# A change to a kernel

A Trainium2 kernel in Tile. Each change is traced through the code before it is run; then its result is given, and at the end why.

## The inputs

From the reference program:

~~~python
kernel_name = 'mk_gnn_preln_d2_gnn_r8_15b216'
~~~

The reference program's inputs, by name, type and shape:

~~~text
x: float32 [12500, 128]
src: int32 [400000]
dst: int32 [400000]
edge_attr_64: float32 [400000, 64]
edge_type_8: int32 [400000]
edge_weight1: float32 [400000, 1]
L0_gnn_We1: float32 [320, 32]
L0_gnn_be1: float32 [32]
L0_gnn_We2: float32 [32, 128]
L0_gnn_be2: float32 [128]
L0_gnn_Wn1: float32 [256, 64]
L0_gnn_bn1: float32 [64]
L0_gnn_Wn2: float32 [64, 128]
L0_gnn_bn2: float32 [128]
L1_gnn_W: float32 [8, 128, 128]
L1_gnn_b: float32 [8, 128]
~~~

## The kernel

This version passes the check below. Parts that the changes do not touch are left out, as marked.

~~~python
from contextlib import ExitStack
import concourse.bass as bass
import concourse.tile as tile
from concourse import mybir
from concourse.bass import ds
from concourse._compat import with_exitstack
F32 = mybir.dt.float32
F32R = mybir.dt.float32r
BF16 = mybir.dt.bfloat16
I32 = mybir.dt.int32
AF = mybir.ActivationFunctionType
OP = mybir.AluOpType
AX = mybir.AxisListType
ENG = mybir.EngineType
PSUM = bass.MemoryType.PSUM
DRAM = bass.MemoryType.DRAM
P = 128
D = 128
DE = 64
R = 8
N = 12500
E = 400000
EPS = 1e-5
NJ = -(-N // P)
NP = P * NJ
GJ = 7
CT = 8
CE = CT * P
SC = 3
ST = SC * CT
NT = -(-E // P)
NC = -(-E // CE)
NS = -(-NC // SC)
NSP = NS + NS % 2
NCP = NSP * SC
NTP = NCP * CT
CR = next(i for i in range(P, 0, -1) if NCP % i == 0)
CQ = NCP // CR
WB = 42
WR = 3 * WB
T0 = 12 * CT
NONE = 16384
LAG = 60
DONE = "done"
LEAST = [(N * s * SC * CE) // E - LAG for s in range(NS)]
@with_exitstack
def gnn_kernel(
    ctx: ExitStack,
    tc: tile.TileContext,
    x: bass.AP,
    src: bass.AP,
    dst_t: bass.AP,
    et: bass.AP,
    ew: bass.AP,
    dst_c: bass.AP,
# ... lines 56 to 61 left out
    wn1: bass.AP,
    bn1: bass.AP,
    wn2: bass.AP,
    bn2: bass.AP,
    w: bass.AP,
    b: bass.AP,
    eye: bass.AP,
    iota: bass.AP,
    nodes: bass.AP,
    least: bass.AP,
    out: bass.AP,
):
    nc = tc.nc
    block = nc.cur_bb
    queues = {}
    def traced():
        return len(block.bb.instructions)
    def in_order(start, *engines):
        for i in block.bb.instructions[start:]:
            if i.engine in engines:
                if i.engine in queues:
                    tc.add_manual_dep(
                        i, queues[i.engine].name,
                        mybir.DependencyInfo(mybir.DependencyClass.NoSync,
                                             mybir.DependencyReason.DATA), reason="in order")
                queues[i.engine] = i
    start = traced()
    const = ctx.enter_context(tc.tile_pool(name="const", bufs=1))
    dram = ctx.enter_context(tc.tile_pool(name="dram", bufs=1, space=DRAM))
    tab_a = dram.tile([NP, 32], F32, name="tab_a")
    tab_cb = dram.tile([NP * 3, 96], BF16, name="tab_cb")
    agg0_d = dram.tile([NP + P, D], F32, name="agg0_d")
    x1_d = dram.tile([NP + P, D], F32, name="x1_d")
    agg_d = dram.tile([NP + P, D], F32, name="agg_d")
    tab_h = dram.tile([NP + P, R * D], F32, name="tab_h")
    rel_d = dram.tile([NCP, CE], BF16, name="rel_d")
    ends_d = dram.tile([2, NCP], F32, name="ends_d")
    span_d = dram.tile([1, NSP], F32, name="span_d")
    ident = const.tile([P, P], F32, name="ident")
    w_node = const.tile([P, P], F32, name="w_node")
    eps_t = const.tile([P, 1], F32, name="eps_t")
    nc.vector.memset(eps_t, EPS)
    src0 = const.tile([P, T0], I32, name="src0")
    src_sb = const.tile([P, NTP], I32, name="src_sb")
    iota_f = const.tile([P, P], F32, name="iota_f")
    nid = const.tile([WR, 1], F32, name="nid")
    nid_b = const.tile([WR, CE], BF16, name="nid_b")
    w_ea = const.tile([P, 64], F32, name="w_ea")
    w_e2 = const.tile([P, 4, D], F32, name="w_e2")
    w_msg = const.tile([P, 64], F32, name="w_msg")
    w_n2 = const.tile([P, 2 * D], F32, name="w_n2")
    b_e1 = const.tile([P, 1], F32, name="b_e1")
    b_e2 = const.tile([P, 1], F32, name="b_e2")
    b_n1 = const.tile([P, 1], F32, name="b_n1")
    b_n2 = const.tile([P, D], F32, name="b_n2")
    w_f = const.tile([P, R * D], F32, name="w_f")
    b_f = const.tile([P, R * D], F32, name="b_f")
    ew_sb = const.tile([P, NTP], F32, name="ew_sb")
    hidx_sb = const.tile([P, NTP], I32, name="hidx_sb")
    rel_t = const.tile([P, NTP], F32, name="rel_t")
    rel_s = const.tile([P, NTP], F32, name="rel_s")
    cidx = const.tile([1, NCP], I32, name="cidx")
    span = const.tile([1, NSP], I32, name="span")
    reach = const.tile([1, NSP], I32, name="reach")
    bad = const.tile([1, 1], I32, name="bad")
    base = const.tile([P, NSP], F32, name="base")
    gpool = ctx.enter_context(tc.tile_pool(name="gather", bufs=1))
# ... lines 129 to 131 left out
    groups, g = [], 0
    while g < NJ:
        n = min(GJ if g else 4, NJ - g)
        groups.append((g, n))
        g += n
    def zero(zeros, table):
        rows = table.rearrange("(p j) d -> p j d", p=P)
        for g in range(0, NJ + 1, 4):
            n = min(4, NJ + 1 - g)
            nc.sync.dma_start(rows[:, g:g + n, :], zeros[:, :n, :])
            yield
    kept = tc.tile_pool(name="n0k", bufs=1)
    keep = kept.__enter__()
    with tc.tile_pool(name="n0", bufs=2) as pool, \
            tc.tile_pool(name="n0_ps", bufs=4, space=PSUM) as psum:
        warm = pool.tile([P, 1], F32, name="warm")
        nc.scalar.activation(warm, eps_t, AF.Sqrt)
        xs = []
        for i, (g, n) in enumerate(groups):
            xg = pool.tile([P, GJ, D], F32, name="xg", bufs=7)
# ... lines 152 to 159 left out
        acbs, xms, quads = [], [], []
        DVE_CENTRES = (0, len(groups) - 2, len(groups) - 1)
        def products():
            i, q, m, hT = quads.pop(0)
            (acb, rs), (g, n) = acbs[i], groups[i]
            pn = psum.tile([P, 4, P], F32, name="pn")
# ... lines 166 to 171 left out
            if q + m == n:
                at = pool.tile([P, GJ, 32], F32, name="at")
# ... lines 174 to 176 left out
        def turned(i):
            n = groups[i][1]
            for q in range(0, n, 4):
                m = min(4, n - q)
                pt = psum.tile([P, 4, P], F32, name="pt")
                for j in range(m):
                    nc.tensor.transpose(pt[:, j, :], xms[i][:, q + j, :], ident)
                hT = pool.tile([P, 4, P], F32, name="hT", bufs=4)
                nc.scalar.activation(hT[:, :m, :], pt[:, :m, :], AF.Relu)
                quads.append((i, q, m, hT))
                if len(quads) > 2:
                    products()
        for i, (xg, (g, n)) in enumerate(zip(xs, groups)):
            if i % 4 == 0:
                g0 = g
                st = pool.tile([P, 4 * GJ, 6], F32, name="st")
                rs = keep.tile([P, 4 * GJ], F32, name=f"rs{g}")
# ... lines 194 to 196 left out
            mean = pool.tile([P, GJ], F32, name="mean", bufs=4)
            nc.vector.tensor_add(mean[:, :n], st[:, k:k + n, 1], st[:, k:k + n, 4])
            nc.vector.tensor_scalar(mean[:, :n], mean[:, :n], 0.5, None, op0=OP.mult)
            xm = pool.tile([P, GJ, D], F32, name="xm", bufs=6)
# ... lines 201 to 203 left out
            if i % 4 == 3 or i == len(groups) - 1:
                m = k + n
                dm = pool.tile([P, 4 * GJ], F32, name="dm")
                nc.vector.tensor_sub(dm[:, :m], st[:, :m, 1], st[:, :m, 4])
                var = pool.tile([P, 4 * GJ], F32, name="var")
                nc.vector.tensor_add(var[:, :m], st[:, :m, 2], st[:, :m, 5])
                sq = pool.tile([P, 4 * GJ], F32, name="sq")
# ... lines 211 to 213 left out
                sd = pool.tile([P, 4 * GJ], F32, name="sd")
                nc.scalar.activation(sd[:, :m], var[:, :m], AF.Sqrt, bias=eps_t, scale=1.0 / D)
                nc.vector.reciprocal(rs[:, :m], sd[:, :m])
            acb = keep.tile([P, n, P], F32, name=f"acb{g}")
# ... lines 218 to 225 left out
    with tc.tile_pool(name="n1", bufs=2) as pool:
# ... lines 227 to 243 left out
        rows = pool.tile([CR, CQ, CE], I32, name="rows", bufs=1)
        nc.sync.dma_start(rows, dst_c.rearrange("(s c) e -> s c e", c=CQ))
        lo = pool.tile([CR, CQ], F32, name="lo", bufs=1)
        hi = pool.tile([CR, CQ], F32, name="hi", bufs=1)
        nc.vector.tensor_reduce(lo, rows, AX.X, OP.min)
        nc.sync.dma_start(ends_d[0:1, :].rearrange("o (s c) -> (o s) c", c=CQ), lo)
        rel = pool.tile([CR, CQ, CE], BF16, name="rel", bufs=1)
        nc.vector.tensor_sub(rel, rows, lo[:, :, None].to_broadcast([CR, CQ, CE]))
        nc.sync.dma_start(rel_d.rearrange("(s c) e -> s c e", c=CQ), rel)
        nc.vector.scalar_tensor_tensor(rows, rows, float(N), rows, op0=OP.is_lt, op1=OP.mult)
        nc.vector.tensor_reduce(hi, rows, AX.X, OP.max)
        nc.sync.dma_start(ends_d[1:2, :].rearrange("o (s c) -> (o s) c", c=CQ), hi)
        for (acb, rs), (g, n) in zip(acbs, groups):
            cb = pool.tile([P, GJ, 96], F32, name="cb")
            nc.vector.tensor_tensor(cb[:, :n, :], acb[:, :, 32:128],
                                    rs[:, :, None].to_broadcast([P, n, 96]), op=OP.mult)
            cs = pool.tile([P, GJ, 3, 96], BF16, name="cs")
            nc.scalar.copy(cs[:, :n, 0, :], cb[:, :n, :])
            nc.vector.tensor_sub(cb[:, :n, :], cb[:, :n, :], cs[:, :n, 0, :])
            nc.scalar.copy(cs[:, :n, 1, :], cb[:, :n, :])
            nc.vector.tensor_sub(cs[:, :n, 2, :], cb[:, :n, :], cs[:, :n, 1, :])
            nc.sync.dma_start(cb_g[:, g:g + n, :],
                              cs[:, :n, :, :].rearrange("p j q d -> p j (q d)"))
        los = pool.tile([1, NCP], F32, name="los", bufs=1)
        his = pool.tile([1, NCP], F32, name="his", bufs=1)
        nc.sync.dma_start(los, ends_d[0:1, :])
        nc.sync.dma_start(his, ends_d[1:2, :])
        slo = pool.tile([1, NSP], F32, name="slo", bufs=1)
        shi = pool.tile([1, NSP], F32, name="shi", bufs=1)
        nc.vector.tensor_scalar(cidx, los, 3.0, None, op0=OP.mult)
        nc.vector.tensor_reduce(slo, los.rearrange("o (s c) -> o s c", c=SC), AX.X, OP.min)
        nc.vector.tensor_reduce(shi, his.rearrange("o (s c) -> o s c", c=SC), AX.X, OP.max)
        nc.vector.tensor_copy(span, slo)
        nc.sync.dma_start(span_d, slo)
        nc.sync.dma_start(base, span_d.to_broadcast([P, NSP]))
        nc.sync.dma_start(rel_s.bitcast(I32), dst_s)
        nc.vector.tensor_sub(rel_s.rearrange("p (s t) -> p s t", t=ST),
                             rel_s.bitcast(I32).rearrange("p (s t) -> p s t", t=ST),
                             base[:, :, None].to_broadcast([P, NSP, ST]))
        nc.sync.dma_start(src_sb, src)
        zeros = pool.tile([P, 4, D], F32, name="zeros", bufs=1)
        nc.vector.memset(zeros, 0.0)
        for _ in zero(zeros, agg0_d):
            pass
        v1 = pool.tile([1, NCP], F32, name="v1", bufs=1)
        vs = pool.tile([1, 3], F32, name="vs", bufs=1)
        nc.vector.scalar_tensor_tensor(v1, his, 1.0 - WB, los, op0=OP.add, op1=OP.subtract)
        nc.vector.tensor_reduce(vs[:, 0:1], v1[:, :NC], AX.X, OP.max)
        v2 = pool.tile([1, NSP], F32, name="v2", bufs=1)
        nc.vector.tensor_sub(v2, shi, slo)
        nc.vector.tensor_scalar(reach, v2, 1.0, None, op0=OP.add)
        nc.vector.tensor_scalar(v2, v2, 1.0 - P, None, op0=OP.add)
        nc.vector.tensor_reduce(vs[:, 1:2], v2[:, :NS], AX.X, OP.max)
        v3 = pool.tile([1, NS], F32, name="v3", bufs=1)
        nc.sync.dma_start(v3, least)
        nc.vector.tensor_sub(v3, v3, slo[:, :NS])
        nc.vector.tensor_reduce(vs[:, 2:3], v3, AX.X, OP.max)
        vm = pool.tile([1, 1], F32, name="vm", bufs=1)
        nc.vector.tensor_reduce(vm, vs, AX.X, OP.max)
        nc.vector.tensor_scalar(bad, vm, 0.0, None, op0=OP.is_gt)
    kept.__exit__(None, None, None)
    in_order(start, ENG.SP)
    def gather_a(idx):
        gb = gpool.tile([P, CT, 32], F32, name="gb", bufs=16)
        for t in range(CT):
            nc.gpsimd.indirect_dma_start(
                out=gb[:, t, :], out_offset=None, in_=tab_a,
                in_offset=bass.IndirectOffsetOnAxis(ap=idx(t), axis=0))
        return gb
    class Edges:
        def __init__(self, pool, psum):
            self.pool, self.psum = pool, psum
        def load(self, c, row):
            self.eat = self.pool.tile([P, 512], F32, name="eat", bufs=5)
            nc.sync.dma_start(self.eat, ea[ds(c, 1), :, :].rearrange("o k e -> (o k) e"))
            self.win = self.pool.tile([WR, 96], BF16, name="win", bufs=8)
            nc.sync.dma_start(self.win, tab_cb[ds(row, WR), :])
        def load_rel(self, c):
            self.relb = self.pool.tile([WR, CE], BF16, name="relb", bufs=4)
            nc.sync.dma_start(self.relb, rel_d[c:c + 1, :].to_broadcast([WR, CE]))
        def ends_T(self):
            self.ohT = self.pool.tile([WR, CE], BF16, name="ohT", bufs=4)
            nc.vector.tensor_tensor(self.ohT, self.relb, nid_b, op=OP.is_equal)
        def ends_T_of(self, c, node):
            dstb = self.pool.tile([WR, CE], I32, name="dstb")
            nc.sync.dma_start(dstb, dst_c[ds(c, 1), :].to_broadcast([WR, CE]))
            self.ohT = self.pool.tile([WR, CE], BF16, name="ohT", bufs=4)
            nc.vector.tensor_scalar(self.ohT, dstb, node, None, op0=OP.is_equal)
        def first(self, gb):
            agT = self.pool.tile([P, 256], F32, name="agT", bufs=2)
            nc.vector.transpose(agT, gb.rearrange("p t f -> p (t f)"))
            pre = self.psum.tile([P, 256], F32, name="pre")
            for i in range(2):
                nc.tensor.matmul(pre[64 * i:64 * i + 64, :], w_ea,
                                 self.eat[:, 256 * i:256 * i + 256], start=True, stop=False)
            for a in range(4):
                nc.tensor.matmul(pre[32 * a:32 * a + 32, :], self.win[:, 64:96],
                                 self.ohT[:, 256 * a:256 * a + 256], start=False, stop=True)
            z = self.pool.tile([P, 256], F32, name="z", bufs=2)
            nc.vector.tensor_add(z, pre, agT)
            self.h1 = self.pool.tile([P, 256], F32, name="h1", bufs=2)
            nc.scalar.activation(self.h1, z, AF.Relu, bias=b_e1)
        def second(self):
            self.em = []
            for h in range(2):
                pm = self.psum.tile([P, 512], F32, name=f"pm{h}")
                for i in range(2):
                    a = 2 * h + i
                    nc.tensor.matmul(pm[:, 256 * i:256 * i + 256], w_e2[:, a, :], self.h1,
                                     start=True, stop=True)
                em = self.pool.tile([P, 512], F32, name=f"em{h}", bufs=2)
                nc.scalar.activation(em, pm, AF.Relu, bias=b_e2)
                self.em.append(em)
        def third(self):
            u = self.psum.tile([P, 512], F32, name="u")
            for h in range(2):
                nc.tensor.matmul(u[64 * h:64 * h + 64, :], self.win[:, 0:64],
                                 self.ohT[:, 512 * h:512 * h + 512], start=True, stop=False)
            for h in range(2):
                nc.tensor.matmul(u[64 * h:64 * h + 64, :], w_msg, self.em[h],
                                 start=False, stop=True)
            self.h2 = self.pool.tile([P, 512], F32, name="h2", bufs=2)
            nc.scalar.activation(self.h2, u, AF.Relu, bias=b_n1)
        def fourth(self):
            self.nm = self.pool.tile([P, CT, 2, D], F32R, name="nm", bufs=2)
            vs = []
            for k in range(2):
                pq = self.psum.tile([P, 4, D], F32, name=f"pq{k}")
                for i in range(2):
                    nc.tensor.matmul(pq[:, 2 * i:2 * i + 2, :],
                                     self.h2[:, P * (2 * k + i):P * (2 * k + i) + P], w_n2,
                                     start=True, stop=True)
                v = self.pool.tile([P, 4, D], F32, name="v", bufs=2)
                nc.vector.tensor_add(v, pq, b_n2[:, None, :].to_broadcast([P, 4, D]))
                nc.scalar.activation(self.nm[:, 4 * k:4 * k + 4, 0, :], v, AF.Relu)
                vs.append(v)
            for k, v in enumerate(vs):
                nm = self.nm[:, 4 * k:4 * k + 4, :, :]
                nc.vector.scalar_tensor_tensor(nm[:, :, 1, :], v, 0.0, nm[:, :, 0, :],
                                               op0=OP.max, op1=OP.subtract)
        def ends(self, rel):
            self.oh = self.pool.tile([P, CT, P], F32R, name="oh", bufs=2)
            nc.vector.tensor_tensor(self.oh, iota_f[:, None, :].to_broadcast([P, CT, P]),
                                    rel[:, :, None].to_broadcast([P, CT, P]), op=OP.is_equal)
        def fifth(self, acc, start, stop):
            for i in range(CT):
                nc.tensor.matmul(acc, self.oh[:, i, :],
                                 self.nm[:, i, :, :].rearrange("p q d -> p (q d)"),
                                 start=(start and i == 0), stop=(stop and i == CT - 1))
    def window0(pool, row, n):
        aw = pool.tile([P, D], F32, name="aw0", bufs=2)
        nc.sync.dma_start(aw[:n, :], agg0_d[ds(row, n), :])
        return aw
    def add0(pool, aw, acc, n):
        a2 = pool.tile([P, D], F32, name="a20", bufs=2)
        nc.vector.tensor_add(a2[:n, :], aw[:n, :], acc[:n, 0:D])
        nc.vector.tensor_add(a2[:n, :], a2[:n, :], acc[:n, D:2 * D])
        return a2
    def deviation(pool, xt):
        st = pool.tile([P, 6], F32, name="st1", bufs=3)
        nc.vector.bn_stats(st, xt)
        mv = pool.tile([P, 2], F32, name="mv1", bufs=3)
        nc.vector.bn_aggr(mv, st)
        sd = pool.tile([P, 1], F32, name="sd1", bufs=3)
        nc.scalar.activation(sd, mv[:, 1:2], AF.Sqrt, bias=eps_t)
        return mv, sd
    def normed(pool, xt, mv, sd):
        rs = pool.tile([P, 1], F32, name="rs1", bufs=3)
        nc.vector.reciprocal(rs, sd)
        t = pool.tile([P, D], F32, name="t1", bufs=3)
        nc.vector.tensor_scalar(t, xt, mv[:, 0:1], rs, op0=OP.subtract, op1=OP.mult)
        return t
    def plus_normed(pool, xt, mv, sd):
        x0 = pool.tile([P, D], F32, name="x0", bufs=3)
        nc.vector.scalar_tensor_tensor(x0, normed(pool, xt, mv, sd), 0.0, xt,
                                       op0=OP.max, op1=OP.add)
        return x0
    def rows_h(pool, psum, row, x0, aw, banks):
        x1 = pool.tile([P, D], F32, name="x1", bufs=3)
        nc.vector.tensor_add(x1, x0, aw)
        nc.sync.dma_start(x1_d[ds(row, P), :], x1)
        nc.sync.dma_start(out[ds(row, P), :], x1)
        mv, sd = deviation(pool, x1)
        yield
        t = normed(pool, x1, mv, sd)
        yield
        pt = psum.tile([P, 512], F32, name=banks[0])
        nc.tensor.transpose(pt[:, 0:P], t, ident)
        hT = pool.tile([P, P], F32, name="hT1", bufs=3)
        nc.scalar.activation(hT, pt[:, 0:P], AF.Relu)
        ht = pool.tile([P, R * D], F32, name="ht1", bufs=3)
        phs = [None, None]
        for k in range(3):
            yield
            if k:
                cols = slice(512 * (k - 1), 512 * k)
                nc.vector.tensor_add(ht[:, cols], phs[k - 1], b_f[:, cols])
                nc.sync.dma_start(tab_h[ds(row, P), cols], ht[:, cols])
            if k < 2:
                phs[k] = psum.tile([P, 512], F32, name=banks[1 + k])
                nc.tensor.matmul(phs[k], hT, w_f[:, 512 * k:512 * k + 512], start=True, stop=True)
    def table_h(pool, psum, row, banks=("ph", "ph", "ph")):
        xt = pool.tile([P, D], F32, name="xt", bufs=3)
        nc.sync.dma_start(xt, x[ds(row, P), :])
        aw = pool.tile([P, D], F32, name="aw1")
        nc.sync.dma_start(aw, agg0_d[ds(row, P), :])
        yield
        mv, sd = deviation(pool, xt)
        yield
        x0 = plus_normed(pool, xt, mv, sd)
        yield from rows_h(pool, psum, row, x0, aw, banks)
    with tc.tile_pool(name="e0", bufs=2) as pool, \
            tc.tile_pool(name="e0_ps", bufs=1, space=PSUM) as psum:
        start = traced()
        chunks, accs, work = {}, {}, []
        waiting = []
        active = []
        begun = 0
        def tables(upto):
            first = begun + len(waiting)
            waiting.extend(range(first, upto))
        def start_one(banks=("ph", "ph", "ph")):
            nonlocal begun
            active.append([table_h(pool, psum, waiting.pop(0) * P, banks), 0])
            begun += 1
            go_on(active[-1])
        def go_on(one):
            one[1] += 1
            if next(one[0], DONE) is DONE:
                active.remove(one)
        def node_steps():
            for one in list(active):
                go_on(one)
            if waiting and (not active or active[-1][1] > (3 if len(waiting) > 1 else 4)):
                start_one()
        def load(c):
            e = Edges(pool, psum)
            row = nc.values_load(cidx[0:1, c:c + 1], engines=[ENG.SP], min_val=0,
                                 max_val=3 * (N - 1),
                                 skip_runtime_bounds_check_because="a chunk's least dst is a node")
            e.load_rel(c)
            e.load(c, nc.s_assert_within(
                row, 0, 3 * (NP - WB), skip_runtime_bounds_check_because="WB < NP - N"))
            chunks[c] = e
        def prepare():
            zeros = pool.tile([P, 4, D], F32, name="zeros", bufs=1)
            nc.vector.memset(zeros, 0.0)
            nc.sync.dma_start(w_f.rearrange("i (r o) -> i r o", r=R), w.rearrange("r i o -> i r o"))
            nc.sync.dma_start(b_f, b.to_broadcast([P, R * D]))
            yield
            nc.sync.dma_start(hidx_sb, et)
            yield
            nc.sync.dma_start(rel_t.bitcast(I32), dst_t)
            yield
            nc.sync.dma_start(ew_sb, ew)
            nc.vector.scalar_tensor_tensor(hidx_sb, src_sb, float(R), hidx_sb,
                                           op0=OP.mult, op1=OP.add)
            yield
            nc.vector.tensor_sub(rel_t.rearrange("p (s t) -> p s t", t=ST),
                                 rel_t.bitcast(I32).rearrange("p (s t) -> p s t", t=ST),
                                 base[:, :, None].to_broadcast([P, NSP, ST]))
            nc.sync.dma_start(x1_d[NP:NP + P, :], zeros[:, 0, :])
            yield from zero(zeros, agg_d)
        def sum_up(c):
            s, k = divmod(c, SC)
            if k == 0:
                row = nc.values_load(
                    span[0:1, s:s + 1], engines=[ENG.SP], min_val=0, max_val=N - 1,
                    skip_runtime_bounds_check_because="a span's least dst is a node")
                x0 = None
                if s == NS - 1:
                    xt = pool.tile([P, D], F32, name="xt", bufs=3)
                    nc.sync.dma_start(xt, x[ds(row, P), :])
                    x0 = plus_normed(pool, xt, *deviation(pool, xt))
                accs[s] = row, window0(pool, row, P), x0, psum.tile([P, 2 * D], F32, name="acc")
            row, aw, x0, acc = accs[s]
            stop = k == SC - 1 or c == NC - 1
            chunks.pop(c).fifth(acc, k == 0, stop)
            if not stop:
                return
            a2 = add0(pool, aw, acc, P)
            if s < NS - 1:
                nc.sync.dma_start(agg0_d[ds(row, P), :], a2)
                tables(NJ if s == NS - 2 else max(0, LEAST[s + 1] // P))
            else:
                active.insert(0, [rows_h(pool, psum, row, x0, a2, ("pre", "pq0", "pq1")), 0])
                while active:
                    for one in list(active):
                        go_on(one)
        def fourth(c):
            chunks[c].fourth()
        def ends_T(c):
            if c < NC:
                chunks[c].ends_T()
        prepared = prepare()
        AHEAD = 3
        for i in range(-AHEAD, NC + 1):
            if 0 <= i + AHEAD < NC:
                load(i + AHEAD)
            if i < 0:
                continue
            new, old = i < NC, 0 < i
            if i == 0:
                ends_T(0)
            if i == NC - 1:
                fourth(i - 1)
                sum_up(i - 1)
                old = False
                while active or len(waiting) > 2:
                    if not active:
                        start_one()
                    go_on(active[0])
                spare = [("ph", "pm0", "pm1"), ("u", "ph", "u")]
                while waiting:
                    start_one(spare.pop(0))
            if new:
                gb = gather_a(lambda t: (src0 if i * CT < T0 else src_sb)[
                    :, i * CT + t:i * CT + t + 1])
                chunks[i].first(gb)
            if old:
                fourth(i - 1)
            if new:
                chunks[i].second()
                ends_T(i + 1)
                chunks[i].ends(rel_s[:, i * CT:(i + 1) * CT])
            if i == NC - 1:
                for one in active:
                    while one[1] < 4:
                        go_on(one)
            if old:
                sum_up(i - 1)
            if new:
                chunks[i].third()
            if i < NC - 1:
                node_steps()
            if i > 4:
                next(prepared, None)
        in_order(start, ENG.SP, ENG.DVE, ENG.Activation, ENG.PE)
    tab_hr = tab_h[0:NP, :].rearrange("n (r o) -> (n r) o", r=R)
    def gather_h(pool, idx):
        hg = pool.tile([P, D], F32, name="hg", bufs=24)
        nc.gpsimd.indirect_dma_start(
            out=hg, out_offset=None, in_=tab_hr,
            in_offset=bass.IndirectOffsetOnAxis(ap=idx, axis=0))
        return hg
    def sums(pool, iota_p, acc, hg, rel, ew_t, start, stop):
        oh = pool.tile([P, P], F32, name="oh1", bufs=4)
        nc.vector.tensor_scalar(oh, iota_p, rel, ew_t, op0=OP.is_equal, op1=OP.mult)
        nc.tensor.matmul(acc, oh, hg, start=start, stop=stop)
    def add_out(pool, acc, row):
        aw = pool.tile([P, D], F32, name="aw")
        nc.sync.dma_start(aw, agg_d[ds(row, P), :])
        xw = pool.tile([P, D], F32, name="xw1")
        nc.sync.dma_start(xw, x1_d[ds(row, P), :])
        a2 = pool.tile([P, D], F32, name="a2")
        nc.vector.tensor_add(a2, aw, acc)
        nc.sync.dma_start(agg_d[ds(row, P), :], a2)
        o = pool.tile([P, D], F32, name="o")
        nc.vector.scalar_tensor_tensor(o, a2, 0.0, xw, op0=OP.max, op1=OP.add)
        nc.sync.dma_start(out[ds(row, P), :], o)
    with tc.tile_pool(name="e1", bufs=2) as pool, \
            tc.tile_pool(name="e1_io", bufs=1, space=PSUM) as iop, \
            tc.tile_pool(name="e1_acc", bufs=2, space=PSUM) as accp:
        iota_p = iop.tile([P, P], F32, name="iota_p")
        nc.scalar.copy(iota_p, iota_f)
        for s in range(NS):
            row = nc.values_load(
                span[0:1, s:s + 1], engines=[ENG.SP], min_val=0, max_val=N - 1,
                skip_runtime_bounds_check_because="a span's least dst is a node")
            acc = accp.tile([P, D], F32, name="acc1")
            t1 = min(NT, (s + 1) * ST)
            for t in range(s * ST, t1):
                hg = gather_h(pool, hidx_sb[:, t:t + 1])
                sums(pool, iota_p, acc, hg, rel_t[:, t:t + 1], ew_sb[:, t:t + 1],
                     t == s * ST, t == t1 - 1)
            add_out(pool, acc, row)
    def windows(step, layer):
        with tc.For_i(0, NS, 1) as s:
            far = nc.values_load(
                reach[0:1, ds(s, 1)], min_val=1, max_val=N,
                skip_runtime_bounds_check_because="a span's dst are nodes")
            least_dst = nc.values_load(
                span[0:1, ds(s, 1)], engines=[ENG.SP], min_val=0, max_val=N - 1,
                skip_runtime_bounds_check_because="a span's least dst is a node")
            body = layer(s)
            with tc.For_i(0, far, step) as off:
                body(nc.s_assert_within(
                    least_dst + off, 0, N - 1,
                    skip_runtime_bounds_check_because="a window starts no later than a dst"))
    def span_of(pool, s, name, v, dtype):
        c = pool.tile([P, ST], dtype, name=name)
        nc.vector.tensor_copy(c, v[:, ds(s * ST, ST)])
        return c
    def again():
        with tc.tile_pool(name="g0", bufs=1) as pool:
            zeros = pool.tile([P, 4, D], F32, name="zeros")
            nc.vector.memset(zeros, 0.0)
            for table in (agg0_d, agg_d):
                for _ in zero(zeros, table):
                    pass
        with tc.tile_pool(name="g1", bufs=2) as pool, \
                tc.tile_pool(name="g1_ps", bufs=1, space=PSUM) as psum:
            def layer0(s):
                srci = span_of(pool, s, "srci", src_sb, I32)
                rel = span_of(pool, s, "rel0", rel_s, F32)
                node = pool.tile([WR, 1], F32, name="node")
                nc.vector.tensor_add(node, nid, base[0:WR, ds(s, 1)])
                def body(row):
                    acc = psum.tile([P, 2 * D], F32, name="acc")
                    for k in range(SC):
                        c = s * SC + k
                        e = Edges(pool, psum)
                        e.load(c, row * 3)
                        e.ends_T_of(c, node)
                        e.first(gather_a(lambda t: srci[:, k * CT + t:k * CT + t + 1]))
                        e.second()
                        e.third()
                        e.fourth()
                        e.ends(rel[:, k * CT:(k + 1) * CT])
                        e.fifth(acc, k == 0, k == SC - 1)
                    a2 = add0(pool, window0(pool, row, WB), acc, WB)
                    nc.sync.dma_start(agg0_d[ds(row, WB), :], a2[:WB, :])
                    nc.vector.tensor_scalar(node, node, float(WB), None, op0=OP.add)
                    nc.vector.tensor_scalar(rel, rel, -float(WB), None, op0=OP.add)
                return body
            windows(WB, layer0)
            with tc.For_i(0, NP, P) as row:
                for _ in table_h(pool, psum, row):
                    pass
        with tc.tile_pool(name="g2", bufs=2) as pool, \
                tc.tile_pool(name="g2_acc", bufs=2, space=PSUM) as accp:
            def layer1(s):
                hidx = span_of(pool, s, "hidx", hidx_sb, I32)
                ews = span_of(pool, s, "ews", ew_sb, F32)
                rel = span_of(pool, s, "rel1", rel_t, F32)
                def body(row):
                    acc = accp.tile([P, D], F32, name="acc1")
                    for t in range(ST):
                        sums(pool, iota_f, acc, gather_h(pool, hidx[:, t:t + 1]),
                             rel[:, t:t + 1], ews[:, t:t + 1], t == 0, t == ST - 1)
                    add_out(pool, acc, row)
                    nc.vector.tensor_scalar(rel, rel, -float(P), None, op0=OP.add)
                return body
            windows(P, layer1)
    flag = nc.values_load(bad[0:1, 0:1], min_val=0, max_val=1,
                          skip_runtime_bounds_check_because="it is 0 or 1")
    with tc.If(flag > 0):
        again()
def arrays_of(a):
    import numpy as np
    def pad(v, n, fill):
        p = np.full((n,) + v.shape[1:], fill, v.dtype)
        p[:len(v)] = v
        return p
    def by_tile(v):
        return v.reshape(NTP, P).T
    n = NTP * P
    src = pad(a["src"], n, 0)
    dst = pad(a["dst"], n, NONE)
    et = pad(a["edge_type_8"], n, 0)
    ew = pad(a["edge_weight1"].reshape(-1), n, 0)
    ea = pad(a["edge_attr_64"], NS * SC * CE, 0)
    g = {k[7:]: v for k, v in a.items() if k.startswith("L0_gnn_")}
    given = {
        "x": pad(a["x"], NP + P, 0),
        "src": by_tile(src),
        "dst_t": by_tile(dst),
        "et": by_tile(et),
        "ew": by_tile(ew),
        "dst_c": dst.reshape(NCP, CT, 4, 32).transpose(0, 2, 1, 3).reshape(NCP, CE),
        "dst_s": dst.reshape(NCP, 2, 4, 2, 2, 32).transpose(2, 5, 0, 4, 1, 3).reshape(P, NTP),
        "ea": ea.reshape(NS * SC, CT, 2, 2, 32, DE).transpose(0, 3, 5, 2, 1, 4)
                .reshape(NS * SC, P, 512),
        "we1": g["We1"],
        "be1": g["be1"].reshape(-1, 1),
        "we2": g["We2"],
        "be2": g["be2"].reshape(-1, 1),
        "wn1": g["Wn1"],
        "bn1": g["bn1"].reshape(-1, 1),
        "wn2": g["Wn2"],
        "bn2": g["bn2"].reshape(1, -1),
        "w": a["L1_gnn_W"],
        "b": a["L1_gnn_b"].reshape(1, -1),
        "eye": np.eye(P, dtype=np.float32),
        "iota": np.tile(np.arange(P, dtype=np.float32), (P, 1)),
        "nodes": (np.arange(WR) // 3).astype(np.float32).reshape(-1, 1),
        "least": np.asarray(LEAST, np.float32).reshape(1, -1),
    }
    return {f"in_{k}": np.ascontiguousarray(v) for k, v in given.items()}
def kernel(**inputs):
    import numpy as np
    import concourse.bacc as bacc
    from concourse.bass_utils import run_bass_kernel_spmd
    arrays = arrays_of({k: np.asarray(v) for k, v in inputs.items()})
    nc = bacc.Bacc("TRN2", target_bir_lowering=False, num_devices=1)
    args = [nc.dram_tensor(name, v.shape, mybir.dt.from_np(v.dtype), kind="ExternalInput").ap()
            for name, v in arrays.items()]
    args.append(nc.dram_tensor("out_0", (NP + P, D), F32, kind="ExternalOutput").ap())
    with tile.TileContext(nc) as tc:
        gnn_kernel(tc, *args)
    r = run_bass_kernel_spmd(nc, [arrays], core_ids=[0])
    return r.results[0]["out_0"][:N]
~~~

## The check

Each version is built for the chip and then run in the instruction-level simulator with its race detector on. The run must end, and the outputs must be finite and agree with the reference within bounds. A version can fail by a data race, a semaphore race, a deadlock, NaN or inf, wrong values, a read of memory that it has not written, or a refusal by the build. The simulator fills memory that was never written with NaN and refuses most reads of bytes that still belong to an earlier tile. Tile gives a tile its slot at its first write; tiles of one tag take their slots in the order in which the code first writes them, while other ready work may be reordered; a deadlock over slots is found when the kernel is built. The race detector takes semaphore waits and drains, with what follows from them, as order. Queue order serves between TensorE's matmuls and transposes, except in the row-tile case below; on another engine it does not order a compute instruction's write after an earlier compute instruction's read, whatever the distance. It also counts as data races, when nothing orders them, two engines on one PSUM bank and 32-partition quadrant, reads included; two matmuls from different row tiles of one tiling mode into one bank and quadrant; and two Pool instructions in which different Q7 cores both read or both write the same 16 partitions, the cores being counted from each operand's start partition. A wait on an engine's compute instruction covers its earlier compute instructions. Most reads of SBUF or PSUM bytes last written under another tensor's name are refused, padding included.

## Change 1, to the kernel above

~~~diff
--- before.py
+++ after.py
@@ -40,9 +40,6 @@
 WR = 3 * WB
 T0 = 12 * CT
 NONE = 16384
-LAG = 60
-DONE = "done"
-LEAST = [(N * s * SC * CE) // E - LAG for s in range(NS)]
 @with_exitstack
 def gnn_kernel(
     ctx: ExitStack,
@@ -68,7 +65,6 @@
     eye: bass.AP,
     iota: bass.AP,
     nodes: bass.AP,
-    least: bass.AP,
     out: bass.AP,
 ):
     nc = tc.nc
@@ -253,17 +249,22 @@
         nc.vector.scalar_tensor_tensor(rows, rows, float(N), rows, op0=OP.is_lt, op1=OP.mult)
         nc.vector.tensor_reduce(hi, rows, AX.X, OP.max)
         nc.sync.dma_start(ends_d[1:2, :].rearrange("o (s c) -> (o s) c", c=CQ), hi)
-        for (acb, rs), (g, n) in zip(acbs, groups):
-            cb = pool.tile([P, GJ, 96], F32, name="cb")
+        nc.sync.dma_start(src_sb, src)
+        def split(i):
+            (acb, rs), (g, n) = acbs[i], groups[i]
+            cb = pool.tile([P, GJ, 96], F32, name="cb", bufs=3)
             nc.vector.tensor_tensor(cb[:, :n, :], acb[:, :, 32:128],
                                     rs[:, :, None].to_broadcast([P, n, 96]), op=OP.mult)
-            cs = pool.tile([P, GJ, 3, 96], BF16, name="cs")
+            cs = pool.tile([P, GJ, 3, 96], BF16, name="cs", bufs=3)
             nc.scalar.copy(cs[:, :n, 0, :], cb[:, :n, :])
             nc.vector.tensor_sub(cb[:, :n, :], cb[:, :n, :], cs[:, :n, 0, :])
             nc.scalar.copy(cs[:, :n, 1, :], cb[:, :n, :])
             nc.vector.tensor_sub(cs[:, :n, 2, :], cb[:, :n, :], cs[:, :n, 1, :])
             nc.sync.dma_start(cb_g[:, g:g + n, :],
                               cs[:, :n, :, :].rearrange("p j q d -> p j (q d)"))
+        half = len(groups) // 2
+        for i in range(half):
+            split(i)
         los = pool.tile([1, NCP], F32, name="los", bufs=1)
         his = pool.tile([1, NCP], F32, name="his", bufs=1)
         nc.sync.dma_start(los, ends_d[0:1, :])
@@ -275,18 +276,16 @@
         nc.vector.tensor_reduce(shi, his.rearrange("o (s c) -> o s c", c=SC), AX.X, OP.max)
         nc.vector.tensor_copy(span, slo)
         nc.sync.dma_start(span_d, slo)
+        nc.sync.dma_start(rel_s.bitcast(I32), dst_s)
+        for i in range(half, len(groups) - 1):
+            split(i)
         nc.sync.dma_start(base, span_d.to_broadcast([P, NSP]))
-        nc.sync.dma_start(rel_s.bitcast(I32), dst_s)
         nc.vector.tensor_sub(rel_s.rearrange("p (s t) -> p s t", t=ST),
                              rel_s.bitcast(I32).rearrange("p (s t) -> p s t", t=ST),
                              base[:, :, None].to_broadcast([P, NSP, ST]))
-        nc.sync.dma_start(src_sb, src)
-        zeros = pool.tile([P, 4, D], F32, name="zeros", bufs=1)
-        nc.vector.memset(zeros, 0.0)
-        for _ in zero(zeros, agg0_d):
-            pass
+        split(len(groups) - 1)
         v1 = pool.tile([1, NCP], F32, name="v1", bufs=1)
-        vs = pool.tile([1, 3], F32, name="vs", bufs=1)
+        vs = pool.tile([1, 5], F32, name="vs", bufs=1)
         nc.vector.scalar_tensor_tensor(v1, his, 1.0 - WB, los, op0=OP.add, op1=OP.subtract)
         nc.vector.tensor_reduce(vs[:, 0:1], v1[:, :NC], AX.X, OP.max)
         v2 = pool.tile([1, NSP], F32, name="v2", bufs=1)
@@ -294,10 +293,13 @@
         nc.vector.tensor_scalar(reach, v2, 1.0, None, op0=OP.add)
         nc.vector.tensor_scalar(v2, v2, 1.0 - P, None, op0=OP.add)
         nc.vector.tensor_reduce(vs[:, 1:2], v2[:, :NS], AX.X, OP.max)
-        v3 = pool.tile([1, NS], F32, name="v3", bufs=1)
-        nc.sync.dma_start(v3, least)
-        nc.vector.tensor_sub(v3, v3, slo[:, :NS])
+        v3 = pool.tile([1, NS - 1], F32, name="v3", bufs=1)
+        nc.vector.tensor_sub(v3, slo[:, 1:NS], slo[:, :NS - 1])
+        nc.vector.tensor_scalar(v3, v3, -float(P), None, op0=OP.add)
         nc.vector.tensor_reduce(vs[:, 2:3], v3, AX.X, OP.max)
+        nc.vector.tensor_copy(vs[:, 3:4], slo[:, 0:1])
+        nc.vector.tensor_scalar(vs[:, 4:5], slo[:, NS - 1:NS], -1.0, float(N - P),
+                                op0=OP.mult, op1=OP.add)
         vm = pool.tile([1, 1], F32, name="vm", bufs=1)
         nc.vector.tensor_reduce(vm, vs, AX.X, OP.max)
         nc.vector.tensor_scalar(bad, vm, 0.0, None, op0=OP.is_gt)
@@ -414,12 +416,12 @@
         nc.vector.tensor_scalar(t, xt, mv[:, 0:1], rs, op0=OP.subtract, op1=OP.mult)
         return t
     def plus_normed(pool, xt, mv, sd):
-        x0 = pool.tile([P, D], F32, name="x0", bufs=3)
+        x0 = pool.tile([P, D], F32, name="x0")
         nc.vector.scalar_tensor_tensor(x0, normed(pool, xt, mv, sd), 0.0, xt,
                                        op0=OP.max, op1=OP.add)
         return x0
     def rows_h(pool, psum, row, x0, aw, banks):
-        x1 = pool.tile([P, D], F32, name="x1", bufs=3)
+        x1 = pool.tile([P, D], F32, name="x1", bufs=2)
         nc.vector.tensor_add(x1, x0, aw)
         nc.sync.dma_start(x1_d[ds(row, P), :], x1)
         nc.sync.dma_start(out[ds(row, P), :], x1)
@@ -429,53 +431,25 @@
         yield
         pt = psum.tile([P, 512], F32, name=banks[0])
         nc.tensor.transpose(pt[:, 0:P], t, ident)
-        hT = pool.tile([P, P], F32, name="hT1", bufs=3)
+        hT = pool.tile([P, P], F32, name="hT1", bufs=2)
         nc.scalar.activation(hT, pt[:, 0:P], AF.Relu)
-        ht = pool.tile([P, R * D], F32, name="ht1", bufs=3)
-        phs = [None, None]
-        for k in range(3):
+        ht = pool.tile([P, R * D], F32, name="ht1", bufs=2)
+        for k in range(2):
+            cols = slice(512 * k, 512 * k + 512)
             yield
-            if k:
-                cols = slice(512 * (k - 1), 512 * k)
-                nc.vector.tensor_add(ht[:, cols], phs[k - 1], b_f[:, cols])
-                nc.sync.dma_start(tab_h[ds(row, P), cols], ht[:, cols])
-            if k < 2:
-                phs[k] = psum.tile([P, 512], F32, name=banks[1 + k])
-                nc.tensor.matmul(phs[k], hT, w_f[:, 512 * k:512 * k + 512], start=True, stop=True)
-    def table_h(pool, psum, row, banks=("ph", "ph", "ph")):
-        xt = pool.tile([P, D], F32, name="xt", bufs=3)
-        nc.sync.dma_start(xt, x[ds(row, P), :])
-        aw = pool.tile([P, D], F32, name="aw1")
-        nc.sync.dma_start(aw, agg0_d[ds(row, P), :])
-        yield
-        mv, sd = deviation(pool, xt)
-        yield
-        x0 = plus_normed(pool, xt, mv, sd)
-        yield from rows_h(pool, psum, row, x0, aw, banks)
+            ph = psum.tile([P, 512], F32, name=banks[1 + k])
+            nc.tensor.matmul(ph, hT, w_f[:, cols], start=True, stop=True)
+            yield
+            nc.vector.tensor_add(ht[:, cols], ph, b_f[:, cols])
+            nc.sync.dma_start(tab_h[ds(row, P), cols], ht[:, cols])
     with tc.tile_pool(name="e0", bufs=2) as pool, \
             tc.tile_pool(name="e0_ps", bufs=1, space=PSUM) as psum:
         start = traced()
-        chunks, accs, work = {}, {}, []
-        waiting = []
+        chunks, spans = {}, {}
         active = []
-        begun = 0
-        def tables(upto):
-            first = begun + len(waiting)
-            waiting.extend(range(first, upto))
-        def start_one(banks=("ph", "ph", "ph")):
-            nonlocal begun
-            active.append([table_h(pool, psum, waiting.pop(0) * P, banks), 0])
-            begun += 1
-            go_on(active[-1])
-        def go_on(one):
-            one[1] += 1
-            if next(one[0], DONE) is DONE:
-                active.remove(one)
-        def node_steps():
-            for one in list(active):
-                go_on(one)
-            if waiting and (not active or active[-1][1] > (3 if len(waiting) > 1 else 4)):
-                start_one()
+        def node_step():
+            if active and next(active[0], "done") == "done":
+                active.pop(0)
         def load(c):
             e = Edges(pool, psum)
             row = nc.values_load(cidx[0:1, c:c + 1], engines=[ENG.SP], min_val=0,
@@ -486,8 +460,6 @@
                 row, 0, 3 * (NP - WB), skip_runtime_bounds_check_because="WB < NP - N"))
             chunks[c] = e
         def prepare():
-            zeros = pool.tile([P, 4, D], F32, name="zeros", bufs=1)
-            nc.vector.memset(zeros, 0.0)
             nc.sync.dma_start(w_f.rearrange("i (r o) -> i r o", r=R), w.rearrange("r i o -> i r o"))
             nc.sync.dma_start(b_f, b.to_broadcast([P, R * D]))
             yield
@@ -504,82 +476,88 @@
                                  base[:, :, None].to_broadcast([P, NSP, ST]))
             nc.sync.dma_start(x1_d[NP:NP + P, :], zeros[:, 0, :])
             yield from zero(zeros, agg_d)
+        class Span:
+            def __init__(self, s):
+                self.row = nc.values_load(
+                    span[0:1, s:s + 1], engines=[ENG.SP], min_val=0, max_val=N - 1,
+                    skip_runtime_bounds_check_because="a span's least dst is a node")
+                self.xt = pool.tile([P, D], F32, name="xt")
+                nc.sync.dma_start(self.xt, x[ds(self.row, P), :])
+            def deviate(self):
+                self.mv, self.sd = deviation(pool, self.xt)
+            def begin(self):
+                self.x0 = plus_normed(pool, self.xt, self.mv, self.sd)
+                self.aw = window0(pool, self.row, P)
+            def end(self, more):
+                a2 = add0(pool, self.aw, self.acc, P)
+                if more:
+                    nc.sync.dma_start(agg0_d[ds(self.row, P), :], a2)
+                active.append(rows_h(pool, psum, self.row, self.x0, a2,
+                                     ("ph", "ph", "ph") if more else ("pre", "pm0", "pm1")))
+                node_step()
         def sum_up(c):
             s, k = divmod(c, SC)
+            of = spans[s]
             if k == 0:
-                row = nc.values_load(
-                    span[0:1, s:s + 1], engines=[ENG.SP], min_val=0, max_val=N - 1,
-                    skip_runtime_bounds_check_because="a span's least dst is a node")
-                x0 = None
-                if s == NS - 1:
-                    xt = pool.tile([P, D], F32, name="xt", bufs=3)
-                    nc.sync.dma_start(xt, x[ds(row, P), :])
-                    x0 = plus_normed(pool, xt, *deviation(pool, xt))
-                accs[s] = row, window0(pool, row, P), x0, psum.tile([P, 2 * D], F32, name="acc")
-            row, aw, x0, acc = accs[s]
+                of.acc = psum.tile([P, 2 * D], F32, name="acc")
             stop = k == SC - 1 or c == NC - 1
-            chunks.pop(c).fifth(acc, k == 0, stop)
-            if not stop:
-                return
-            a2 = add0(pool, aw, acc, P)
-            if s < NS - 1:
-                nc.sync.dma_start(agg0_d[ds(row, P), :], a2)
-                tables(NJ if s == NS - 2 else max(0, LEAST[s + 1] // P))
-            else:
-                active.insert(0, [rows_h(pool, psum, row, x0, a2, ("pre", "pq0", "pq1")), 0])
-                while active:
-                    for one in list(active):
-                        go_on(one)
-        def fourth(c):
-            chunks[c].fourth()
+            chunks.pop(c).fifth(of.acc, k == 0, stop)
+            return spans.pop(s) if stop else None
         def ends_T(c):
             if c < NC:
                 chunks[c].ends_T()
         prepared = prepare()
         AHEAD = 3
-        for i in range(-AHEAD, NC + 1):
-            if 0 <= i + AHEAD < NC:
+        for c in range(min(AHEAD, NC)):
+            load(c)
+        zeros = pool.tile([P, 4, D], F32, name="zeros", bufs=1)
+        nc.vector.memset(zeros, 0.0)
+        for _ in zero(zeros, agg0_d):
+            pass
+        ends_T(0)
+        for i in range(NC + 1):
+            if i + AHEAD < NC:
                 load(i + AHEAD)
-            if i < 0:
-                continue
-            new, old = i < NC, 0 < i
-            if i == 0:
-                ends_T(0)
+            new, old, s = i < NC, 0 < i, i // SC
+            opens = new and i % SC == 0
+            if opens:
+                spans[s] = Span(s)
             if i == NC - 1:
-                fourth(i - 1)
-                sum_up(i - 1)
+                chunks[i - 1].fourth()
+                whole = sum_up(i - 1)
+                if whole:
+                    whole.end(True)
                 old = False
-                while active or len(waiting) > 2:
-                    if not active:
-                        start_one()
-                    go_on(active[0])
-                spare = [("ph", "pm0", "pm1"), ("u", "ph", "u")]
-                while waiting:
-                    start_one(spare.pop(0))
             if new:
                 gb = gather_a(lambda t: (src0 if i * CT < T0 else src_sb)[
                     :, i * CT + t:i * CT + t + 1])
                 chunks[i].first(gb)
             if old:
-                fourth(i - 1)
+                chunks[i - 1].fourth()
+            node_step()
             if new:
                 chunks[i].second()
                 ends_T(i + 1)
                 chunks[i].ends(rel_s[:, i * CT:(i + 1) * CT])
+            if opens:
+                spans[s].deviate()
             if i == NC - 1:
-                for one in active:
-                    while one[1] < 4:
-                        go_on(one)
-            if old:
-                sum_up(i - 1)
+                node_step()
+            whole = sum_up(i - 1) if old else None
             if new:
                 chunks[i].third()
-            if i < NC - 1:
-                node_steps()
-            if i > 4:
-                next(prepared, None)
+            if new and whole:
+                whole.end(True)
+            if opens:
+                spans[s].begin()
+            node_step()
+            next(prepared, None)
+            if i == NC:
+                whole.end(False)
+        while active:
+            node_step()
         in_order(start, ENG.SP, ENG.DVE, ENG.Activation, ENG.PE)
-    tab_hr = tab_h[0:NP, :].rearrange("n (r o) -> (n r) o", r=R)
+    tab_hr = tab_h[0:N, :].rearrange("n (r o) -> (n r) o", r=R)
     def gather_h(pool, idx):
         hg = pool.tile([P, D], F32, name="hg", bufs=24)
         nc.gpsimd.indirect_dma_start(
@@ -601,22 +579,6 @@
         o = pool.tile([P, D], F32, name="o")
         nc.vector.scalar_tensor_tensor(o, a2, 0.0, xw, op0=OP.max, op1=OP.add)
         nc.sync.dma_start(out[ds(row, P), :], o)
-    with tc.tile_pool(name="e1", bufs=2) as pool, \
-            tc.tile_pool(name="e1_io", bufs=1, space=PSUM) as iop, \
-            tc.tile_pool(name="e1_acc", bufs=2, space=PSUM) as accp:
-        iota_p = iop.tile([P, P], F32, name="iota_p")
-        nc.scalar.copy(iota_p, iota_f)
-        for s in range(NS):
-            row = nc.values_load(
-                span[0:1, s:s + 1], engines=[ENG.SP], min_val=0, max_val=N - 1,
-                skip_runtime_bounds_check_because="a span's least dst is a node")
-            acc = accp.tile([P, D], F32, name="acc1")
-            t1 = min(NT, (s + 1) * ST)
-            for t in range(s * ST, t1):
-                hg = gather_h(pool, hidx_sb[:, t:t + 1])
-                sums(pool, iota_p, acc, hg, rel_t[:, t:t + 1], ew_sb[:, t:t + 1],
-                     t == s * ST, t == t1 - 1)
-            add_out(pool, acc, row)
     def windows(step, layer):
         with tc.For_i(0, NS, 1) as s:
             far = nc.values_load(
@@ -668,7 +630,10 @@
                 return body
             windows(WB, layer0)
             with tc.For_i(0, NP, P) as row:
-                for _ in table_h(pool, psum, row):
+                xt = pool.tile([P, D], F32, name="xt")
+                nc.sync.dma_start(xt, x[ds(row, P), :])
+                x0 = plus_normed(pool, xt, *deviation(pool, xt))
+                for _ in rows_h(pool, psum, row, x0, window0(pool, row, P), ("ph", "ph", "ph")):
                     pass
         with tc.tile_pool(name="g2", bufs=2) as pool, \
                 tc.tile_pool(name="g2_acc", bufs=2, space=PSUM) as accp:
@@ -685,9 +650,28 @@
                     nc.vector.tensor_scalar(rel, rel, -float(P), None, op0=OP.add)
                 return body
             windows(P, layer1)
+    def layer1_once():
+        with tc.tile_pool(name="e1", bufs=2) as pool, \
+                tc.tile_pool(name="e1_io", bufs=1, space=PSUM) as iop, \
+                tc.tile_pool(name="e1_acc", bufs=2, space=PSUM) as accp:
+            iota_p = iop.tile([P, P], F32, name="iota_p")
+            nc.scalar.copy(iota_p, iota_f)
+            for s in range(NS):
+                row = nc.values_load(
+                    span[0:1, s:s + 1], engines=[ENG.SP], min_val=0, max_val=N - 1,
+                    skip_runtime_bounds_check_because="a span's least dst is a node")
+                acc = accp.tile([P, D], F32, name="acc1")
+                t1 = min(NT, (s + 1) * ST)
+                for t in range(s * ST, t1):
+                    hg = gather_h(pool, hidx_sb[:, t:t + 1])
+                    sums(pool, iota_p, acc, hg, rel_t[:, t:t + 1], ew_sb[:, t:t + 1],
+                         t == s * ST, t == t1 - 1)
+                add_out(pool, acc, row)
     flag = nc.values_load(bad[0:1, 0:1], min_val=0, max_val=1,
                           skip_runtime_bounds_check_because="it is 0 or 1")
-    with tc.If(flag > 0):
+    with tc.If(flag < 1) as holds:
+        layer1_once()
+    with holds.Else():
         again()
 def arrays_of(a):
     import numpy as np
@@ -727,7 +711,6 @@
         "eye": np.eye(P, dtype=np.float32),
         "iota": np.tile(np.arange(P, dtype=np.float32), (P, 1)),
         "nodes": (np.arange(WR) // 3).astype(np.float32).reshape(-1, 1),
-        "least": np.asarray(LEAST, np.float32).reshape(1, -1),
     }
     return {f"in_{k}": np.ascontiguousarray(v) for k, v in given.items()}
 def kernel(**inputs):
~~~

### Trace

1. Diff in order:
 - `LAG`, `DONE`, `LEAST` and the `least` argument go.
 - n1: the `src_sb` load moves up. `split(i)` has `cb`/`cs` at 3 slots and runs in three batches. The `rel_s` load precedes `base`. The `agg0_d` zeroing leaves. `vs` has 5 columns and `v3` is `NS - 1` wide.
 - `x0` has 2 slots (default); `x1`, `hT1`, `ht1` have 2. `rows_h` is resequenced and `table_h` is gone.
 - e0: `Span` objects replace the per-128-node tables. `zeros` is set and `agg0_d` zeroed after three `load`s. `prepare` starts at i=0. The tail banks are `pre`, `pm0`, `pm1`.
 - `tab_hr` covers `0:N`. Layer 1 moves into `tc.If(flag < 1)`, with `again()` in `Else`.
 - `again` builds the table from `window0` and `rows_h`.

2. Constants. NC = 391, NS = 131, NSP = 132, NCP = 396, NTP = 3168, NJ = 98, NP = 12544, CR = 99, CQ = 4. The groups are 4, then 13 of 7, then 3, so 15. `half` is 7, and the splits are 0..6, 7..13 and 14. Every group is split once, so `tab_cb` is fully written.

3. Names. Is `zeros` bound when `prepare` uses it? The generator body first runs at `next(prepared, None)` inside the loop, after `zeros = pool.tile(...)`. `split` and `Span` read `pool` when called, so each gets the pool of the open block. Both the signature and `given` lose `least`, and it stood last before `out`, so the positional arguments still match.

4. Validity columns. All five `vs` columns are written: `0:1`, `1:2`, `2:3`, `3:4` (`slo[0]`) and `4:5` (`N - P - slo[130]`). `v3` is `slo[s+1] - slo[s] - 128`. A gap of exactly 128 gives 0, which is not bad, and rows `[slo, slo+128)` reach `slo[s+1]-1`. Span 130 starts at edge 399360, near node 12480, so column 4 is about -108. The padding minimum 16384 affects only span 131, which `:NS` and `1:NS` exclude. The mean gap is 96.

5. Does computing h once per span leave wrong rows? After span s, nodes below `slo[s+1]` have their final sum. Rows at or above it are provisional and span s+1 writes them again. Its window reads `agg0_d` in `begin()`, after `whole.end(True)` stored `a2`. When the flag is 0, `slo[0]` is 0, the gaps are at most 128 and the last window passes N, so every row of 0..N-1 is written to `tab_h`, `x1_d` and `out`, finally by its last covering span. Those stores are traced in span order because only `active[0]` advances, and Tile places waits for overlapping writes.

6. Bounds. A row is at most N-1 = 12499, so row+P is at most 12627, inside NP+P = 12672 for `x`, `out`, `tab_h`, `x1_d` and `agg0_d`. `zero` covers P*(NJ+1) = 12672 rows. `hidx` is at most 8*(N-1)+7, inside `tab_h[0:N]`. Padded sources give row 0.

7. Run `rows_h`. It has seven steps: x1 and deviation; normed; transpose and hT; ph0; add; ph1; add and finish. Span 0's `end` at i=3 takes step 1, and the last `node_step` of i=3 takes step 2. i=4 takes 3 and 4, i=5 takes 5 and 6. i=6, after `fourth`, takes step 7 and pops. Span 1's `end` comes later in i=6, so one generator is live. Tag `ph`, one slot: pt is read by ACT before ph0, and ph0's add is traced before the ph1 matmul.

8. Slot cycles under the four in-order queues? `x0` of span s is read in step 1, before `begin()` of s+1 writes its own. `aw0` and `a20` have two slots and one or two live. `mv1`/`sd1`: `deviate()` of s+1 and step 1 of s hold two of three. `xt` is released at `begin()`. `acc`, one slot: span s's is read by `add0` at i=3s+3, and the next is first written at i=3s+4. Every release is traced before the write that needs it, so no cycle forms.

9. The tail. At i=390, 390 % 3 = 0, so `Span(130)` opens. `sum_up(389)` returns span 129, and its `end(True)` appends behind span 128, whose step 7 the `node_step` takes. Span 129 then takes step 1 after `first`, step 2 after `deviate`, and step 3 after `begin()` of 130. Here step 1 still precedes the x0 write of 130. At i=391, `sum_up(390)` has k=0 and c = NC-1, so `whole` is span 130 and not None. The node steps take 4 and 5, and `end(False)` takes 6. The `while` finishes 129, then runs 130 in `pre`, `pm0`, `pm1`, whose earlier readers are all traced.

10. `prepare`. `w_f` and `b_f` load at i=0, ahead of ph0 at i=4. `hidx_sb` uses `src_sb`, loaded in n1. `zero(zeros, agg_d)` ends near i=30. The `x1_d[NP:]` zeros come well before span 130's store into rows past 12544.

11. PSUM. e0 tags are `pre`, `pm0`, `pm1`, `u`, `pq0`, `pq1`, `acc`, `ph`: eight banks. `[P, 512]` fp32 is exactly one bank, so sharing `pre` adds none.

12. SBUF in n1. Const is 82,976 bytes, gather 16,384 and keep about 50,600. Printed n1 tiles are about 51,600: `rows` 16,384, `rel` 8,192, `cb` 8,064, `cs` 12,096, the rest small. That gives about 201,600 of about 212,800. Growth is 6,720 less 2,048 for `zeros`. Lines 227 to 243 are left out, so the total cannot be finished. e0 shrinks.

13. The branch. `flag < 1` with bad = 0 selects `layer1_once`; `Else` directly follows the `If`. Its tiles and pools open and close inside. The gathers of `tab_hr` depend on the dynamic `tab_h` stores before the block, which Tile tracks. iota_p's ACT write and DVE reads are ordered by Tile. Bodies in `again` use legal tags, and `window0(pool, row, P)` fills all 128 rows.

14. Weighing. No printed line yields a fault. The riskiest access is the provisional rows in `tab_h`, `x1_d` and `out`, closed by span-ordered generators, by `v3` and by the two end columns. The residual risks are unseen n1 tiles against the space limit and the large `If` body. The forecast is a pass.

Verdict before the run: it passes the check (chance of passing: 83 in 100).

### Result

The version passed the check.

## Why change 1 passed

A near version read memory that it had not written, or went out of bounds:

~~~text
RuntimeError: Attempt to read data for sbuf tensor w_f_86 (id: 22) accessed memory that's uninitialized
~~~

From that version to this one (the hunks that bear on the fault; 5 others are left out):

~~~diff
--- before.py
+++ after.py
@@ -537,25 +536,27 @@
                 chunks[i - 1].fourth()
             node_step()
-            if opens:
-                spans[s].deviate()
             if new:
                 chunks[i].second()
                 ends_T(i + 1)
                 chunks[i].ends(rel_s[:, i * CT:(i + 1) * CT])
+            if opens:
+                spans[s].deviate()
             if i == NC - 1:
                 node_step()
-            if old:
-                sum_up(i - 1)
+            whole = sum_up(i - 1) if old else None
             if new:
                 chunks[i].third()
+            if new and whole:
+                whole.end(True)
             if opens:
                 spans[s].begin()
             node_step()
-            if i > 4:
-                next(prepared, None)
+            next(prepared, None)
+            if i == NC:
+                whole.end(False)
         while active:
             node_step()
         in_order(start, ENG.SP, ENG.DVE, ENG.Activation, ENG.PE)
-    tab_hr = tab_h[0:NP, :].rearrange("n (r o) -> (n r) o", r=R)
+    tab_hr = tab_h[0:N, :].rearrange("n (r o) -> (n r) o", r=R)
     def gather_h(pool, idx):
         hg = pool.tile([P, D], F32, name="hg", bufs=24)
~~~

The fragile place is the first read of `w_f`. Span 0 reaches `whole.end(True)` at i=3, which runs step 1 of `rows_h`. The closing `node_step()` of i=3 takes step 2, and i=4 takes steps 3 and 4. Step 4 traces `nc.tensor.matmul(ph, hT, w_f[:, cols], start=True, stop=True)`.

What writes `w_f` is the first advance of `prepare()`. The new loop calls `next(prepared, None)` on every trip, so the load is traced at i=0, four trips earlier, and Tile orders the matmul behind it.

The near version had `if i > 4:` above that call, so the first advance came at i=5. Its `sum_up` ended the span at i=3 as well. Its `rows_h` is not among the printed hunks, but the starting kernel's and this version's both put the first `w_f` matmul in step 4, which makes it i=4, one trip too early. Its message names the tensor: `sbuf tensor w_f_86 (id: 22) accessed memory that's uninitialized`. The instruction is not named; that matmul is the likely one. Between the starting kernel and this version, resequencing `rows_h` did not move this read from step 4.

The starting kernel kept the same guard safely: a table there waited for `LEAST[s + 1] // P` to reach a node block. With a gap of 96 and `LAG` 60, that gives 0 at span 0 and first gives 1 at span 1, ended at i=6.

The rule comes from the message and the check: for most reads, bytes must be written, in traced order, before they are read.

On a chip. No chip run of this version is shown, and a pass in the simulator leaves that open.

The trace in hindsight. The forecast was right. Step 10 decided it: `w_f` and `b_f` load at i=0, ahead of ph0 at i=4, resting on the schedule counted in step 7. Step 14 ranked the provisional rows as riskiest instead, a risk that step 5 also closes.

Step 12 is false in one figure: "Const is 82,976 bytes". The printed tiles sum to 82,808 bytes, or 83,040 with each padded to 32 bytes. The conclusion is unaffected.

Step 12 also rested on the left-out n1 lines; the pass settles that the space suffices, and that the large `If` body builds. The run does not show whether `again()` was entered, so that branch counts as not run.

To carry over. When consumers start earlier in a software-pipelined loop while a generator still issues the one-time loads, count the trip of the first read against the trip of the first `next` on that generator, including any guard such as `if i > 4`.
